# A change to a kernel

A Trainium2 kernel in raw Bass. Each change is traced through the code before it is run; then its result is given, and at the end why.

## The inputs

From the reference program:

~~~python
kernel_name = 'mk_prb_d2_jaxref_r8_7497d0'
~~~

The reference program's inputs, by name, type and shape:

~~~text
L0_attn_x: float32 [1, 2048, 128]
L0_attn_wq: float32 [1024, 128]
L0_attn_w_kv_down: float32 [64, 128]
L0_attn_w_k_up: float32 [1024, 64]
L0_attn_w_v_up: float32 [1024, 64]
L0_attn_wo: float32 [128, 1024]
L0_ffn_weight: float32 [128, 128]
L0_ffn_ln_gamma: float32 [128]
L0_ffn_ln_beta: float32 [128]
L1_attn_q_weight: float32 [128, 16, 8]
L1_attn_v_weight: float32 [128, 16, 8]
L1_attn_out_w: float32 [128, 128]
L1_attn_out_b: float32 [128]
L1_ffn_cn_w1: float32 [128, 128]
L1_ffn_cn_b1: float32 [128]
L1_ffn_cn_w2: float32 [128, 64]
L1_ffn_cn_b2: float32 [64]
L1_ffn_cn_w3: float32 [64, 32]
L1_ffn_cn_b3: float32 [32]
L1_ffn_cn_w4: float32 [32, 1]
L1_ffn_cn_b4: float32 [1]
L1_ffn_gc_w1: float32 [128, 64]
L1_ffn_gc_b1: float32 [64]
L1_ffn_gc_w2: float32 [64, 32]
L1_ffn_gc_b2: float32 [32]
L1_ffn_gc_w3: float32 [32, 1]
L1_ffn_gc_b3: float32 [1]
L1_ffn_adaptive_range: float32 [1]
~~~

## The kernel

This version passes the check below. Parts that the changes do not touch are left out, as marked.

~~~python
from contextlib import ExitStack
import concourse.bass as bass
from concourse import mybir
F32 = mybir.dt.float32
BF16 = mybir.dt.bfloat16
F16 = mybir.dt.float16
I32 = mybir.dt.int32
ALU = mybir.AluOpType
ACT = mybir.ActivationFunctionType
AX = mybir.AxisListType
P = 128
S = 2048
D = 128
H = 16
HD = 64
L = 64
PAIRS = H // 2
CH = 512
NCH = S // CH
NT = S // P
UNITS = sum((4 * c + 4) // 2 for c in range(NCH))
LAG = 3
# ... lines 23 to 28 stand in the diff
SUM_SCALE = 32.0
TWIST_SIGNS = (1.0, -1.0, -1.0, 1.0)
NEG = -1.0e30
LN_EPS, FFN_EPS, EPS, QB = 1e-5, 1e-3, 1e-5, 128.0
CYCLES = 3
UNIT = [(c, k) for c in range(NCH) for k in range(0, 4 * c + 4, 2)]
CHUNK_END = {u: c for u, (c, k) in enumerate(UNIT) if k == 4 * c + 2}
PIECES = [(t, k, min(CH, (t + 1) * P - k)) for t in range(NT) for k in range(0, (t + 1) * P, CH)]
# ... lines 37 to 47 stand in the diff
        e, p = divmod((w + AHEAD) * PER_SLOT, MAXES)
        return [(e, p + j) for j in range(PER_SLOT)] if e < 2 or more else []
    first, second, last = [], [], []
    for e, p in pieces(w - 1):
        if p in CHUNK_MAXED:
# ... lines 53 to 60 stand in the diff
            (last if kind == "sum" else first).append((kind, CHUNK_END[u], e))
    return first, second, last
def plan(slots, first, more):
    n, uses = first, {}
    for w in slots:
        uses[w] = []
        for place in works_of_slot(w, more):
            uses[w].append([(*use, n + j) for j, use in enumerate(place)])
            n += len(place)
# ... lines 70 to 76 stand in the diff
def pool_units(g):
    return g // SLOTS * len(POOL_UNITS) + sum(p < g % SLOTS for p in POOL_UNITS)
BODY = plan(range(START, SLOTS + START), 0, True)
LAST = plan(range(START, SLOTS + START), 0, False)
BEFORE = len(PROLOGUE) + len(in_order(plan(range(START), 0, True)))
FIRST = (len(in_order(BODY)) - BEFORE) % WORK_BANKS
PEELED = plan(range(START), FIRST + len(PROLOGUE), True)
FFN_AFTER = (13, 15, 17, 19)
# ... lines 85 to 91 stand in the diff
        def ps(name, shape):
            return ctx.enter_context(nc.psum_tensor(name, shape, F32))
        def sem(name):
            return ctx.enter_context(nc.semaphore(name))
        ST = ps("ST", [P, 3, CH])
        WK = ps("WK", [P, WORK_BANKS, CH])
        OU = ps("OU", [P, CH])
        RS = ps("RS", [P, CH])
        X = sb("X", [P, NT, D])
# ... lines 101 to 103 left out
        XH = sb("XH", [P, S], F16)
        XL = sb("XL", [P, S], F16)
        LT = sb("LT", [P, S], F16)
# ... lines 107 to 116 stand in the diff
        CO = sb("CO", [P, cols.shape[1]])
        RW = sb("RW", [1, rows.shape[1]])
        QS = sb("QS", [P, 2, S], F16)
        QM = sb("QM", [HD + 1, 2, S], F16)
        KK = sb("KK", [P, 2, S], F16)
        KL = sb("KL", [HD + 1, 2, S], F16)
        SG = sb("SG", [P, 4, S], F16)
        PR = sb("PR", [P, PBUF, 2, CH])
        PL = sb("PL", [P, PBUF, 2, CH], F16)
        SUMS = sb("SUMS", [P, 2, 2, CH])
        SUMH = sb("SUMH", [P, 2, 2, CH], F16)
# ... lines 128 to 138 left out
        AM = sb("AM", [P, 6])
        AMG = sb("AMG", [P, 6])
        EX = sb("EX", [P, 6])
        IV = sb("IV", [P, 6])
        SC = sb("SC", [P, 8])
# ... lines 144 to 146 left out
        IDH = sb("IDH", [P, P], F16)
        MK = sb("MK", [P, 2, P], BF16)
        SEL = sb("SEL", [P, 1])
        SELB = sb("SELB", [P, 1], BF16)
        EPSC = sb("EPSC", [P, 2])
# ... lines 152 to 159 stand in the diff
        ZT = XNT
# ... lines 161 to 166 stand in the diff
        S0 = XN[:, :, :].rearrange("p (c t) d -> p c (t d)", c=NCH)
        H3 = PR[:, 2, 1, :]
        TH = PL[:, :, :, :].bitcast(F32).rearrange("p b j n -> p b (j n)")
        B4 = (ST[:, 0, :], ST[:, 1, :], ST[:, 2, :], WK[:, 2, :])
# ... lines 171 to 174 left out
        NB = (WK[:, 0, :], WK[:, 1, :], OU[:, :], RS[:, :])
# ... lines 176 to 181 left out
        x_in, w_in, m_in = sem("x_in"), sem("w_in"), sem("m_in")
        t_in, g_in = sem("t_in"), sem("g_in")
        dve = sem("dve_chain")
        pool = sem("pool_chain")
        var_ready, std_ready = sem("var_ready"), sem("std_ready")
        xn_ready, xnt_ready, xt_copied = sem("xn_ready"), sem("xnt_ready"), sem("xt_copied")
        split_ready, am_ready, amg_ready = sem("split_ready"), sem("am_ready"), sem("amg_ready")
        iv_ready, wd_ready, w0_high, w0_ready = sem("iv_ready"), sem("wd_ready"), sem("w0_high"), sem("w0_ready")
        latt_ready, latt_high, latt_used = sem("latt_ready"), sem("latt_high"), sem("latt_used")
        lats_ready, lats_high, lats_used = sem("lats_ready"), sem("lats_high"), sem("lats_used")
        gg_ready, gg_scale, gg_high, gg_used = sem("gg_ready"), sem("gg_scale"), sem("gg_high"), sem("gg_used")
        w_scaled, w_high, w_low = sem("w_scaled"), sem("w_high"), sem("w_low")
        const_ready, kl_ready = sem("const_ready"), sem("kl_ready")
        rd2_ready, z_scaled = sem("rd2_ready"), sem("z_scaled")
        z_ready, zt_ready, zt_copied = sem("z_ready"), sem("zt_ready"), sem("zt_copied")
        zmax_ready, zmaxg_ready, wf_ready = sem("zmax_ready"), sem("zmaxg_ready"), sem("wf_ready")
        ffn_ready = sem("ffn_ready")
# ... lines 199 to 204 stand in the diff
        piece_done, mneg_ready, mparts_ready = sem("piece_done"), sem("mneg_ready"), sem("mparts_ready")
        mt_copied, mrow_stacked = sem("mt_copied"), [sem("mrow_stacked0"), sem("mrow_stacked1")]
        scores_ready, probs_ready = sem("scores_ready"), sem("probs_ready")
        low_probs, low_probs_pool = sem("low_probs"), sem("low_probs_pool")
        ou_copied, rs_copied, sums_high, sums_low = sem("ou_copied"), sem("rs_copied"), sem("sums_high"), sem("sums_low")
        unit_summed = sem("unit_summed")
        rl_ready, acc_ready = sem("rl_ready"), sem("acc_ready")
        x1_stats, x1_std, x1n, x1t, x1t_copied = (sem("x1_stats"), sem("x1_std"), sem("x1n"), sem("x1t"),
                                                  sem("x1t_copied"))
        m1_ready, m1_copied = sem("m1_ready"), sem("m1_copied")
        gc_mm, gc_act, gc_done = sem("gc_mm"), sem("gc_act"), sem("gc_done")
        layer1, layer2, layer3, layer4 = sem("layer1"), sem("layer2"), sem("layer3"), sem("layer4")
        h1_ready, h2_ready, h3_ready, th_ready = sem("h1_ready"), sem("h2_ready"), sem("h3_ready"), sem("th_ready")
        s0_ready = sem("s0_ready")
# ... lines 219 to 224 stand in the diff
            return (2 * (w % SLOTS) + j - 2 * START) % (2 * SLOTS) % 3
        def bank_read(kind, a, e, i):
            if kind == "rope":
                return rope_copied, i * ROPES + a + 1
            if kind == "max":
                return piece_done, i * (2 * MAXES) + e * MAXES + a + 1
            chunks = i * (2 * NCH) + e * NCH + a
            if kind == "mrow":
                return mt_copied, chunks + 1
            return (rl_ready, chunks + 1) if kind == "sum" else (acc_ready, chunks + NCH + 1)
        @block.sync
        def _(sp):
            sp.dma_start(X[:, :, :], x.rearrange("(t p) d -> p t d", p=P)).then_inc(x_in, 16)
# ... lines 238 to 248 stand in the diff
                sp.dma_start(WV[:, :, half, :], wv.rearrange("(h d) l -> d h l", d=HD)).then_inc(g_in, 16)
            sp.dma_start(WO[:, :, :], woT.rearrange("(h d) m -> d h m", d=HD)).then_inc(g_in, 16)
            def stack_q(slot, i, pair_):
                n = pair_ * (2 * NCH)
                q0 = slot * HD
                sp.wait_ge(high_ready, i * (2 * NCH) + (n + NCH))
                sp.wait_ge(low_ready, i * (2 * NCH) + (n + NCH))
                if pair_:
                    sp.wait_ge(scores_ready, 2 * (i * SLOTS + (slot + 1) * UNITS))
                sp.dma_start(QS[0:HD, slot, :], SG[q0:q0 + HD, 0, :]).then_inc(stacked[slot], 16)
                sp.dma_start(QS[HD:P, slot, :], SG[q0:q0 + HD, 1, :]).then_inc(stacked[slot], 16)
            def stack_k(slot, i, pair_):
                n, q0 = pair_ * (2 * NCH), slot * HD
                sp.wait_ge(high_ready, i * (2 * NCH) + (n + 2 * NCH))
                sp.dma_start(KK[0:HD, slot, :], SG[q0:q0 + HD, 2, :]).then_inc(stacked[slot], 16)
                sp.dma_start(KK[HD:P, slot, :], SG[q0:q0 + HD, 2, :]).then_inc(stacked[slot], 16)
                sp.dma_start(QM[0:HD, slot, :], SG[q0:q0 + HD, 0, :]).then_inc(stacked_low[slot], 16)
                sp.wait_ge(low_ready, i * (2 * NCH) + (n + 2 * NCH))
                sp.dma_start(KL[0:HD, slot, :], SG[q0:q0 + HD, 3, :]).then_inc(stacked_low[slot], 16)
            def mrow(i, e, c):
                sp.wait_ge(mt_copied, i * (2 * NCH) + e * NCH + c + 1)
                sp.dma_start(QM[HD:HD + 1, e % 2, c * CH:(c + 1) * CH], MT[:, c % 2, :]).then_inc(mrow_stacked[c % 2], 16)
            for slot in range(2):
                stack_q(slot, 0, 0)
                stack_k(slot, 0, 0)
# ... lines 274 to 283 stand in the diff
                    stack_k(0, i, 1)
                for e, c in ((1, 3),) + (((2, 0), (2, 1)) if more else ()):
                    mrow(i, e, c)
                if more:
# ... lines 288 to 290 left out
            with sp.Fori(0, PAIRS - 1) as i:
                pair(i, True)
            pair(PAIRS - 1, False)
            for n in range(CYCLES * NCH):
                c = n % NCH
                cs = slice(c * CH, (c + 1) * CH)
                if n < NCH:
                    sp.wait_ge(x1t_copied, c + 1)
                else:
                    sp.wait_ge(cn_out, n - NCH + 1)
# ... lines 301 to 304 left out
            for c in range(NCH):
                sp.wait_ge(y_done, c + 1)
                sp.dma_start(out.rearrange("(t p) d -> p t d", p=P)[:, 4 * c:4 * c + 4, :],
                             X[:, 4 * c:4 * c + 4, :]).then_inc(stored, 16)
            sp.wait_ge(stored, 16 * NCH)
        @block.tensor
        def _(pe):
# ... lines 312 to 353 left out
            def ffn(c):
# ... lines 355 to 358 left out
                    pe.wait_ge(acc_ready, c - 1)
                for t in range(4):
                    mm = pe.matmul(FFN_BANKS[c][:, t * P:(t + 1) * P],
# ... lines 362 to 373 stand in the diff
                    mm = pe.matmul(bank, w(WQL), XH[:, cs], start=False, stop=True)
                else:
                    pe.matmul(bank, w(WKH), LT[:, cs], start=True, stop=False)
                    mm = pe.matmul(bank, w(WKL), LT[:, cs], start=False, stop=True)
                mm.then_inc(rope_ready, 1)
            def max_piece(p, n, slot):
                t, k, w = PIECES[p]
                bank = WK[:, bank_of(n), 0:w]
# ... lines 382 to 384 left out
                if diagonal:
                    mm = pe.matmul(WK[:, bank_of(n), w - P:w], IDB[:, :], MK[:, 0, :], start=False, stop=True)
# ... lines 387 to 429 left out
            def sums(e, c, n):
                rows_ = HD if c == 0 else P
                for t in range(4):
                    for part in (SUMH, SUML):
                        mm = pe.matmul(WK[:, bank_of(n), t:t + 1], part[0:rows_, c % 2, 1, t * P:(t + 1) * P],
                                       SELB[0:rows_, :], start=part is SUMH, stop=part is SUML, skip_group_check=True)
                mm.then_inc(sum_ready, 1)
            def outs(e, c, n, i):
                at = bass.ds(i * (2 * D) + e * D, D) if not isinstance(i, int) else slice((2 * i + e) * D, (2 * i + e + 1) * D)
                for t in range(4):
                    o, ts = WK[:, bank_of(n), t * P:(t + 1) * P], slice(t * P, (t + 1) * P)
# ... lines 441 to 444 left out
            def pair(i, slots, more, before=None):
                units = i * SLOTS
                used = list(before or [])
                def work(kind, a, e, n):
                    if len(used) < WORK_BANKS:
                        was = in_order(BODY)[len(used) - WORK_BANKS:][0]
                        assert was[0] == "max" or was[:2] == ("sum", 0)
                        if was[0] == "sum":
                            pe.wait_ge(rl_ready, i * (2 * NCH) + 1)
                        pe.wait_ge(piece_done, i * (2 * MAXES) + PIECES_BEFORE)
                        pe.wait_ge(mt_copied, i * (2 * NCH) + ROWS_BEFORE)
                    else:
                        was, b, f = used[-WORK_BANKS][:3]
# ... lines 458 to 464 stand in the diff
                        if a == 0:
                            pe.wait_ge(stacked[e % 2], i * 64 + 64 * (e // 2 + 1))
                        max_piece(a, n, e % 2)
                    elif kind == "sum":
# ... lines 469 to 472 left out
                for w, (first, second, last) in slots.items():
                    g = w + LAG
                    made = g < SLOTS or more
                    for use in first:
                        work(*use)
# ... lines 478 to 496 left out
                    for use in last:
                        work(*use)
            pe.wait_ge(const_ready, 1)
            for n, (kind, a) in enumerate(PROLOGUE):
                if n >= WORK_BANKS:
                    was, b = PROLOGUE[n - WORK_BANKS]
                    pe.wait_ge({"rope": rope_product, "max": piece_done, "mrow": mt_copied}[was], b + 1)
                if kind == "rope":
                    if n == 0:
                        pe.wait_ge(w0_ready, 2)
# ... lines 507 to 519 stand in the diff
                    if a == 0:
                        pe.wait_ge(stacked[0], 64)
                    max_piece(a, n + FIRST, 0)
                    if a in FFN_AFTER:
                        ffn(FFN_AFTER.index(a))
# ... lines 525 to 542 left out
            pe.wait_ge(ou_copied, H * NCH)
            pe.wait_ge(rs_copied, H * NCH)
            pe.wait_ge(probs_ready, 2 * H * UNITS)
            pe.wait_ge(acc_ready, H * NCH + NCH)
            def layer_1(n):
                cs = slice(n % NCH * CH, (n % NCH + 1) * CH)
# ... lines 549 to 631 left out
        def _(v):
# ... lines 633 to 646 left out
            for t in range(NT):
                last = v.bn_stats(ST6[:, t, :], X[:, t, :])
# ... lines 649 to 654 left out
            for t in range(NT):
                v.tensor_scalar(XN[:, t, :], X[:, t, :], MV[:, t, 0:1], RD[:, t:t + 1],
                                ALU.subtract, ALU.mult).then_inc(xn_ready, 1)
            link(v.tensor_tensor(RD2[:, :], MV[:, :, 1], RD[:, :], ALU.mult))
# ... lines 659 to 667 stand in the diff
            v.tensor_copy(IDH[:, :], mat(IDENT))
            v.tensor_copy(MK[:, 0, :], mat(MASK_QK))
            v.tensor_copy(MK[:, 1, :], mat(MASK_KQ)).then_inc(const_ready, 1)
            def powers_of_two(a, b):
# ... lines 672 to 674 left out
                return v.reciprocal(IV[:, a:b], EX[:, a:b])
# ... lines 676 to 678 left out
            v.tensor_scalar(WT[:, 0:P], mat(WD2), IV[:, 1:2], None, ALU.mult).then_inc(wd_ready, 1)
            v.wait_ge(m1_ready, 1)
            v.tensor_tensor(M1[:, 0, :], RS[:, 0:D], mat(BLK), ALU.mult).then_inc(m1_copied, 1)
            for c in range(NCH):
                cs = slice(c * CH, (c + 1) * CH)
                v.wait_ge(xt_copied, c + 1)
# ... lines 685 to 692 stand in the diff
                v.tensor_tensor(LT[L:P, cs], B4[c][L:P, :], LT[L:P, cs], ALU.subtract).then_inc(latt_used, 1)
            v.wait_ge(m1_ready, 2)
            v.tensor_copy(M1[:, 1, :], RS[:, 0:D]).then_inc(m1_copied, 1)
            link(v.tensor_scalar(SC[:, 1:2], EX[:, 0:1], EX[:, 1:2], HD ** -0.5, ALU.mult, ALU.mult))
            v.tensor_scalar(SC[:, 0:1], SC[:, 1:2], EX[:, 2:3], None, ALU.mult)
            def z_part_1():
                v.wait_ge(zt_copied, NCH)
                v.tensor_reduce(AM[:, 0:1], ZT[:, :], AX.X, ALU.max, apply_absolute_value=True)\
                    .then_inc(zmax_ready, 1)
            def z_part_2():
                v.wait_ge(zmaxg_ready, 1)
                link(v.reciprocal(SC[:, 2:3], AMG[:, 0:1]))
                link(v.tensor_scalar(SC[:, 2:3], SC[:, 2:3], QB, None, ALU.mult))
                link(v.tensor_scalar(ZT[:, :], ZT[:, :], SC[:, 2:3], QB - EPS, ALU.mult, ALU.min))
                v.tensor_scalar(ZT[:, :], ZT[:, :], EPS - QB, None, ALU.max).then_inc(z_ready, 1)
            def other_weights():
# ... lines 709 to 711 left out
                v.tensor_reduce(AM[:, 5:6], mat(W_FFN), AX.X, ALU.add, apply_absolute_value=True).then_inc(am_ready, 1)
            def scales():
                v.wait_ge(amg_ready, 3)
                link(powers_of_two(3, 5))
                v.tensor_scalar(SC[:, 6:7], IV[:, 3:4], IV[:, 4:5], None, ALU.mult).then_inc(gg_scale, 1)
# ... lines 717 to 724 left out
                v.tensor_scalar(WT[:, P:2 * P], WT[:, P:2 * P], -12582912.0, None, ALU.add).then_inc(wf_ready, 1)
                link(v.tensor_scalar(SC[:, 5:6], AMG[:, 0:1], SC[:, 3:4], 1.0 / QB, ALU.mult, ALU.mult))
            def gg_lows():
                for q in range(4):
                    at = slice(q * CH, (q + 1) * CH)
                    v.wait_ge(gg_high, q + 1)
                    v.scalar_tensor_tensor(out=GGL[:, at], in0=GG_BANKS[q], scalar=SC[:, 6:7], in1=GGH[:, at],
                                           op0=ALU.mult, op1=ALU.subtract).then_inc(gg_used, 1)
            def add_ffn(c):
                if c == 0:
                    v.wait_ge(low_ready, 2 * NCH)
                v.wait_ge(ffn_ready, c + 1)
                v.scalar_tensor_tensor(out=ACC[:, 4 * c:4 * c + 4, :].rearrange("p t d -> p (t d)"),
                                       in0=FFN_BANKS[c], scalar=SC[:, 5:6],
                                       in1=X[:, 4 * c:4 * c + 4, :].rearrange("p t d -> p (t d)"),
                                       op0=ALU.mult, op1=ALU.add).then_inc(acc_ready, 1)
# ... lines 741 to 747 left out
            def mneg(c, i, e):
# ... lines 749 to 758 left out
                v.tensor_scalar(MM[:, c % 2, :], best, -1.0 / MSHIFT, None, ALU.mult).then_inc(mparts_ready, 1)
            def mrow_copy(c, n, chunks):
                v.wait_ge(mrow_ready, chunks + 1)
                v.tensor_copy(MT[:, c % 2, :], WK[:, bank_of(n), :].bitcast(F16)[0:4, 0:P]).then_inc(mt_copied, 1)
            def low_of(g, units):
# ... lines 764 to 766 left out
                if k0 < 4 * c:
                    last = v.tensor_tensor(PL[:, b, :, :], PR[:, b, :, :], PH[:, b, :, :], ALU.subtract)
                else:
                    for j in range(2):
                        n0 = (k0 + j - 4 * c) * P
                        last = v.tensor_tensor(PL[:, b, j, n0:CH], PR[:, b, j, n0:CH], PH[:, b, j, n0:CH],
                                               ALU.subtract)
                last.then_inc(low_probs, 1)
            def recip(c, n, chunks):
                v.wait_ge(sum_ready, chunks + 1)
                v.reciprocal(RL[:, c % 2, :], WK[:, bank_of(n), 0:4]).then_inc(rl_ready, 1)
            def add_out(c, n, chunks):
# ... lines 779 to 781 left out
                for t in range(4):
                    a = ACC[:, 4 * c + t, :]
                    last = v.scalar_tensor_tensor(out=a, in0=WK[:, bank_of(n), t * P:(t + 1) * P],
# ... lines 785 to 805 left out
            def stats(c):
                v.wait_ge(acc_ready, (H - 1) * NCH + c + 1 + NCH)
# ... lines 808 to 813 left out
            def pair(i, slots, more):
                for w, (first, second, last) in slots.items():
# ... lines 816 to 820 left out
                    for kind, c, e, _ in first:
                        if kind == "out" and e == 1 and not more and c < NCH - 1:
                            stats(c)
            for n, (kind, a) in enumerate(PROLOGUE, FIRST):
                if kind == "rope":
                    k, c, swapped = a // 2, a // 2 % NCH, a % 2
                    v.wait_ge(rope_ready, a + 1)
                    if k >= 2 and swapped == 0:
                        v.wait_ge(low_ready, k - 1)
                    v.tensor_tensor(RB0[:, k % 2, swapped, :], WK[:, bank_of(n), :],
                                    (COS, SIN)[swapped][:, c * CH:(c + 1) * CH], ALU.mult)\
                        .then_inc(rope_product, 1)
                    if swapped:
                        v.wait_ge(rope_product, a + 1)
                        v.tensor_tensor(RB0[:, k % 2, 0, :], RB0[:, k % 2, 0, :], RB0[:, k % 2, 1, :], ALU.add)\
                            .then_inc(rope_summed, 1)
# ... lines 837 to 843 stand in the diff
                        for g in range(2):
                            v.wait_ge(lats_high, g + 1)
                            v.tensor_tensor(LS[:, 8 * g:8 * g + 8, 1, :],
                                            LATS_BANKS[g][:, :].rearrange("p (t l) -> p t l", l=L),
                                            LS[:, 8 * g:8 * g + 8, 0, :], ALU.subtract).then_inc(lats_used, 1)
                elif kind == "max":
# ... lines 850 to 854 left out
                    if a - 2 in FFN_AFTER:
                        add_ffn(FFN_AFTER.index(a - 2))
# ... lines 857 to 868 left out
            for t in range(NT):
                v.tensor_scalar(XN[:, t, :], ACC[:, t, :], MV[:, t, 0:1], RD[:, t:t + 1],
                                ALU.subtract, ALU.mult).then_inc(x1n, 1)
# ... lines 872 to 878 left out
            v.tensor_scalar(TC[:, 4:5], TC[:, 9:10], 1.0 / S, None, ALU.mult).then_inc(gc_done, 1)
# ... lines 880 to 884 left out
            for cyc in range(CYCLES):
                for c in range(NCH):
                    cs = slice(c * CH, (c + 1) * CH)
# ... lines 888 to 895 left out
                for c in range(NCH):
                    cs = slice(c * CH, (c + 1) * CH)
                    v.wait_ge(th_ready, cyc * NCH + c + 1)
                    prod = v.tensor_tensor(TH[:, c, :], TH[:, c, :], TW[:, cs], ALU.mult)
                    if cyc < CYCLES - 1:
                        link(prod)
                        v.tensor_tensor(COS[:, cs], S0[:, c, :], TH[:, c, :], ALU.add).then_inc(cn_out, 1)
                    else:
                        prod.then_inc(cn_out, 1)
            for c in range(NCH):
                v.wait_ge(y_ready, c + 1)
                v.tensor_tensor(X[:, 4 * c:4 * c + 4, :].rearrange("p t d -> p (t d)"),
                                ACC[:, 4 * c:4 * c + 4, :].rearrange("p t d -> p (t d)"),
                                B4[c], ALU.add).then_inc(y_done, 1)
        @block.scalar
        def _(act):
# ... lines 912 to 915 left out
            for c in range(NCH):
                act.wait_ge(xnt_ready, c + 1)
                act.activation(XNT[:, c * CH:(c + 1) * CH], B4[c], ACT.Copy)
# ... lines 919 to 925 stand in the diff
            def high(k, n, rb=RB):
                kind, c = divmod(k, NCH)
                act.wait_ge(rope_summed, n + 1)
                act.activation(SG[:, 2 * kind, c * CH:(c + 1) * CH], rb[:, k % 2, 0, :], ACT.Copy).then_inc(high_ready, 1)
            def probs(g, units):
                c, k0 = UNIT[g % UNITS]
                act.wait_ge(unit_summed, units + g + 1)
                for j in range(2):
                    n0 = max(0, k0 + j - 4 * c) * P
                    act.wait_ge(scores_ready, 2 * (units + g) + j + 1)
                    act.activation(PR[:, g % PBUF, j, n0:CH], ST[:, scores_bank(g - LAG, j), n0:CH], ACT.Exp,
                                   scale=SC[:, 0:1]).then_inc(probs_ready, 1)
            def copy_chunk(e, c, w, i):
                act.wait_ge(unit_summed, i * SLOTS + PBUF + w + 1)
                if not isinstance(i, int) or i > 0 or c >= 2:
                    act.wait_ge(acc_ready, i * (2 * NCH) + e * NCH + c - 1 + NCH)
                n = i * (2 * NCH) + e * NCH + c + 1
                act.activation(SUMS[:, c % 2, 0, :], OU[:, :], ACT.Copy, scale=1.0 / SUM_SCALE).then_inc(ou_copied, 1)
                act.activation(SUMS[:, c % 2, 1, :], RS[:, :], ACT.Copy).then_inc(rs_copied, 1)
# ... lines 945 to 957 stand in the diff
                                act.wait_ge(stacked[slot], i * 64 + 64)
                                act.wait_ge(stacked_low[slot], i * 32 + 32)
                        high(k, i * (2 * NCH) + 2 * NCH + k)
                    for kind, a, e, n in second:
                        if kind == "rope":
                            rope_copy(a, n, i)
                    if w + LAG < SLOTS or more:
                        probs(w + LAG, i * SLOTS)
                    e, u = divmod(w, UNITS)
                    if u in CHUNK_END and (w < SLOTS or more):
                        copy_chunk(e, CHUNK_END[u], w, i)
            for k in range(2 * NCH):
                high(k, k, RB0)
                if k == NCH:
                    for g in range(2):
                        act.wait_ge(lats_ready, g + 1)
                        act.activation(LS[:, 8 * g:8 * g + 8, 0, :],
                                       LATS_BANKS[g][:, :].rearrange("p (t l) -> p t l", l=L), ACT.Copy)\
                            .then_inc(lats_high, 1)
            act.wait_ge(split_ready, NCH)
            for c in range(NCH):
                act.wait_ge(zt_ready, c + 1)
                act.activation(ZT[:, c * CH:(c + 1) * CH], ZT_BANKS[c], ACT.Identity, bias=CO[:, BETA:BETA + 1],
# ... lines 981 to 993 stand in the diff
            with act.Fori(0, PAIRS - 1) as i:
                pair(i, BODY, True)
            pair(PAIRS - 1, LAST, False)
# ... lines 997 to 999 left out
            for c in range(NCH):
                act.wait_ge(x1t, c + 1)
                act.activation(XNT[:, c * CH:(c + 1) * CH], B4[c], ACT.Copy)\
# ... lines 1003 to 1005 left out
            for cyc in range(CYCLES):
# ... lines 1007 to 1026 left out
                for c in range(NCH):
# ... lines 1028 to 1030 left out
                    act.activation(TH[:, c, :], NB[c], ACT.Tanh, bias=TC[:, 10:11], scale=0.5).then_inc(th_ready, 1)
        @block.gpsimd
        def _(pool):
            pool.memset(KL[HD:HD + 1, :, :], MSHIFT).then_inc(kl_ready, 1)
            pool.wait_ge(kl_ready, 1)
            pool.wait_ge(am_ready, 1)
            pool.partition_all_reduce(AMG[:, 0:3], AM[:, 0:3], P, bass.bass_isa.ReduceOp.max).then_inc(amg_ready, 1)
# ... lines 1038 to 1040 left out
            for t in range(NT):
                last = pool.tensor_scalar(Z[:, t, :], XN[:, t, :], RD2[:, t:t + 1], None, ALU.mult)
            last.then_inc(z_scaled, 1)
            def rotated(k):
                kind, c = divmod(k, NCH)
                return 2 * kind, slice(c * CH, (c + 1) * CH)
            def add(k, n):
                pool.wait_ge(rope_product, n * 2 + 2)
                pool.tensor_tensor(RB[:, k % 2, 0, :], RB[:, k % 2, 0, :], RB[:, k % 2, 1, :], ALU.add).then_inc(rope_summed, 1)
            def low(k, n, rb=RB):
                part, cs = rotated(k)
                pool.wait_ge(high_ready, n + 1)
                pool.tensor_tensor(SG[:, part + 1, cs], rb[:, k % 2, 0, :], SG[:, part, cs], ALU.subtract)\
                    .then_inc(low_ready, 1)
            for k in range(2 * NCH):
# ... lines 1056 to 1062 stand in the diff
            pool.partition_all_reduce(AMG[:, 3:5], AM[:, 3:5], P, bass.bass_isa.ReduceOp.max).then_inc(amg_ready, 1)
            pool.partition_all_reduce(AMG[:, 5:6], AM[:, 5:6], P, bass.bass_isa.ReduceOp.add).then_inc(amg_ready, 1)
            pool.wait_ge(amg_ready, 3)
            scale_weights(0)
            pool.wait_ge(w_scaled, 1)
            pool.wait_ge(zmax_ready, 1)
            pool.partition_all_reduce(AMG[:, 0:1], AM[:, 0:1], P, bass.bass_isa.ReduceOp.max)\
                .then_inc(zmaxg_ready, 1)
# ... lines 1071 to 1080 stand in the diff
                pool.wait_ge(probs_ready, 2 * (units + g + 1))
                pool.tensor_tensor(PL[:, g % PBUF, :, :], PR[:, g % PBUF, :, :], PH[:, g % PBUF, :, :], ALU.subtract)\
                    .then_inc(low_probs_pool, 1)
            def pair(i, slots, more):
                for w, (first, second, last) in slots.items():
                    if (w + 2 < SLOTS or more) and (w + 2) % SLOTS in POOL_UNITS:
                        low_of(w + 2, i * SLOTS)
                    e, u = divmod(w - 1, UNITS)
                    if u in CHUNK_END and w > 0 and (w - 1 < SLOTS or more):
                        c = CHUNK_END[u]
# ... lines 1091 to 1111 stand in the diff
            pair(PAIRS - 1, LAST, False)
def causal(transposed):
    import numpy as np
    m = np.triu(np.full((P, P), NEG, np.float32), 1)
    return m.T if transposed else m
def rotary():
    import numpy as np
    inv = (1.0 / np.float32(10000.0) ** (np.arange(0, HD, 2, dtype=np.float32) / np.float32(HD))).astype(np.float32)
    ang = (np.arange(S, dtype=np.float32)[None, :] * inv[:, None]).astype(np.float64)
    cos, sin = np.cos(ang).astype(np.float32), np.sin(ang).astype(np.float32)
    return np.concatenate([cos] * 4), np.concatenate([-sin, sin] * 2)
def kernel(**inputs):
    import numpy as np
    import concourse.bacc as bacc
# ... lines 1126 to 1133 stand in the diff
        full[:a.shape[0], :a.shape[1]] = a
        return full
    q1, v1 = (g[f"L1_attn_{n}_weight"].reshape(D, D) for n in "qv")
    wd = g["L0_attn_w_kv_down"].T
    blocks = np.kron(np.eye(H, dtype=np.float32), np.full((D // H, D // H), (D // H) ** -0.5, np.float32))
    c, z = "L1_ffn_cn_", "L1_ffn_gc_"
    mats = [np.eye(P, dtype=np.float32), np.concatenate([wd, wd], 1), g["L0_ffn_weight"],
            causal(False), causal(True),
            q1, q1.T, v1, g["L1_attn_out_w"].T, blocks,
            g[c + "w1"], g[c + "w2"], np.concatenate([g[c + "w3"]] * 2), np.broadcast_to(np.concatenate([g[c + "w4"]] * 4), (P, P)),
            g[z + "w1"], g[z + "w2"], np.broadcast_to(g[z + "w3"], (32, P))]
    vecs = [g[c + "b1"], np.tile(g[c + "b2"], 2), np.tile(g[c + "b3"], 4), np.broadcast_to(g[c + "b4"], (P,)),
            g[z + "b1"], g[z + "b2"], np.broadcast_to(g[z + "b3"], (P,)),
            np.broadcast_to(g["L1_ffn_adaptive_range"], (P,)), np.repeat(TWIST_SIGNS, P // 4),
            g["L0_ffn_ln_gamma"], g["L0_ffn_ln_beta"]]
    cols = np.zeros((P, len(vecs)), np.float32)
    for n, vec in enumerate(vecs):
        cols[:vec.size, n] = vec
# ... lines 1152 to 1158 stand in the diff
    nc = bacc.Bacc("TRN2", target_bir_lowering=False, num_devices=1)
    arrays = {k: np.ascontiguousarray(a) for k, a in arrays.items()}
    args = {k: nc.dram_tensor(k, a.shape, mb.dt.from_np(a.dtype), kind="ExternalInput").ap()
            for k, a in arrays.items()}
    args["out"] = nc.dram_tensor("out", (S, D), F32, kind="ExternalOutput").ap()
    build(nc, **args)
    r = run(nc, [arrays], core_ids=[0])
    return np.asarray(r.results[0]["out"]).reshape(1, S, D)
~~~

## The check

Each version is built for the chip and then run in the instruction-level simulator with its race detector on. The run must end, and the outputs must be finite and agree with the reference within bounds. A version can fail by a data race, a semaphore race, a deadlock, NaN or inf, wrong values, a read of memory that it has not written, or a refusal by the build. The simulator fills memory that was never written with NaN and refuses most reads of bytes that still belong to an earlier tile. The race detector takes semaphore waits and drains, with what follows from them, as order. Queue order serves between TensorE's matmuls and transposes, except in the row-tile case below; on another engine it does not order a compute instruction's write after an earlier compute instruction's read, whatever the distance. It also counts as data races, when nothing orders them, two engines on one PSUM bank and 32-partition quadrant, reads included; two matmuls from different row tiles of one tiling mode into one bank and quadrant; and two Pool instructions in which different Q7 cores both read or both write the same 16 partitions, the cores being counted from each operand's start partition. A wait on an engine's compute instruction covers its earlier compute instructions. Most reads of SBUF or PSUM bytes last written under another tensor's name are refused, padding included.

## Change 1, to the kernel above

~~~diff
--- before.py
+++ after.py
@@ -23,6 +23,7 @@
 WORK_BANKS = 3
 POOL_UNITS = (26, 28, 32, 34, 36)
 HIGH_LAG = 3
+WCOLS = (PAIRS + 1) * P
 PBUF = 4
 RA_BUFS = 4
 MSHIFT = 2048.0
@@ -37,11 +38,11 @@
 MAXES = len(PIECES)
 PER_SLOT = 2
 AHEAD = 13
-ROPES = 4 * NCH
-ROPE_FIRST = 5
+ROPES = 2 * NCH
 SUM_LAG, OUT_LAG = 3, 4
 SLOTS = 2 * UNITS
 START = 5
+ROPE_SLOTS = tuple(START + 3 * k // 2 for k in range(ROPES))
 CHUNK_MAXED = {max(p for p, (t, _, _) in enumerate(PIECES) if t // 4 == c): c for c in range(NCH)}
 def works_of_slot(w, more):
     def pieces(w):
@@ -53,8 +54,8 @@
             first.append(("mrow", CHUNK_MAXED[p], e))
     for (e, p), place in zip(pieces(w), (first, second)):
         place.append(("max", p, e))
-    if more and 0 <= w - ROPE_FIRST < ROPES:
-        second.append(("rope", w - ROPE_FIRST, 2))
+    if more and w in ROPE_SLOTS:
+        second.append(("rope", ROPE_SLOTS.index(w), 2))
     for lag, kind in ((SUM_LAG, "sum"), (OUT_LAG, "out")):
         e, u = divmod(w - lag, UNITS)
         if e >= 0 and (e < 2 or more) and u in CHUNK_END:
@@ -70,7 +71,7 @@
     return uses
 def in_order(uses):
     return [use for w in uses for place in uses[w] for use in place]
-PROLOGUE = [("rope", r) for r in range(ROPES)]
+PROLOGUE = [("rope", r) for r in range(2 * ROPES)]
 for _p in range(AHEAD * PER_SLOT):
     PROLOGUE += [("max", _p)] + ([("mrow", CHUNK_MAXED[_p])] if _p in CHUNK_MAXED else [])
 POOL_LOWS = [{g - UNITS * e for g in POOL_UNITS if g // UNITS == e} for e in range(2)]
@@ -85,7 +86,7 @@
 SCORES_AFTER = 21
 PIECES_BEFORE = (START + AHEAD) * PER_SLOT
 ROWS_BEFORE = sum(kind == "mrow" for kind, *_ in PROLOGUE + in_order(PEELED))
-def build(nc, x, wqT, wqpT, wkT, wkpT, wv, woT, mats, cols, rows, cosT, sinT, out):
+def build(nc, x, wqT, wkT, wv, woT, mats, cols, rows, cosT, sinT, out):
     with ExitStack() as ctx:
         def sb(name, shape, dt=F32):
             return ctx.enter_context(nc.sbuf_tensor(name, shape, dt))
@@ -107,10 +108,10 @@
         LS = sb("LS", [P, NT, 2, L], F16)
         COS = sb("COS", [P, S])
         SIN = sb("SIN", [P, S])
-        WQH = sb("WQH", [P, 2, H * HD], F16)
-        WQL = sb("WQL", [P, 2, H * HD], F16)
-        WKH = sb("WKH", [P, 2, H * HD], F16)
-        WKL = sb("WKL", [P, 2, H * HD], F16)
+        WQH = sb("WQH", [P, WCOLS], F16)
+        WQL = sb("WQL", [P, WCOLS], F16)
+        WKH = sb("WKH", [P, WCOLS], F16)
+        WKL = sb("WKL", [P, WCOLS], F16)
         GGH = sb("GGH", [P, H * D], F16)
         GGL = sb("GGL", [P, H * D], BF16)
         MA = sb("MA", [P, mats.shape[1]])
@@ -152,8 +153,8 @@
         WT = sb("WT", [P, 2 * D])
         M1 = sb("M1", [P, 2, D])
         RAW = PR[:, :, :, :].rearrange("p b j n -> p (b j n)")
-        WQ = RAW[:, 0:2 * H * HD].rearrange("p (a n) -> p a n", a=2)
-        WKU = RAW[:, 2 * H * HD:4 * H * HD].rearrange("p (a n) -> p a n", a=2)
+        WQ = RAW[:, 0:WCOLS]
+        WKU = RAW[:, WCOLS:2 * WCOLS]
         WV = SUMS[0:HD, :, :, :].rearrange("p b s n -> p (b s n)").rearrange("p (h a l) -> p h a l", h=H, a=2)
         WO = PL[0:HD, :, :, :].bitcast(F32).rearrange("p b j n -> p (b j n)").rearrange("p (h m) -> p h m", h=H)
         Z = XN
@@ -161,6 +162,7 @@
         RA = XN[:, :, :].rearrange("p (b t) d -> p b (t d)", b=RA_BUFS)
         RB = XNT[:, :].rearrange("p (b j n) -> p b j n", b=2, j=2)
         RB0 = ACC[:, :, :].rearrange("p (b j t) d -> p b j (t d)", b=2, j=2)
+        RSW = X[:, :, :].rearrange("p (b t) d -> p b (t d)", b=RA_BUFS)
         TW = SG[:, 0:2, :].bitcast(F32).rearrange("p a n -> p (a n)")
         H1 = PR[:, :, 0, :]
         H2 = PR[:, 0:2, 1, :]
@@ -199,6 +201,7 @@
         rope_ready, max_ready, mrow_ready = sem("rope_ready"), sem("max_ready"), sem("mrow_ready")
         sum_ready, out_ready = sem("sum_ready"), sem("out_ready")
         rope_copied, rope_product, rope_summed = sem("rope_copied"), sem("rope_product"), sem("rope_summed")
+        halves_swapped = [sem(f"halves_swapped{b}") for b in range(RA_BUFS)]
         high_ready, low_ready = sem("high_ready"), sem("low_ready")
         stacked = [sem("slot0_stacked"), sem("slot1_stacked")]
         stacked_low = [sem("slot0_low_stacked"), sem("slot1_low_stacked")]
@@ -219,6 +222,8 @@
         swapped_in, cn_out = [sem(f"swapped_in{c}") for c in range(NCH)], sem("cn_out")
         y_ready, y_done, stored = sem("y_ready"), sem("y_done"), sem("stored")
         block = ctx.enter_context(nc.Block())
+        def first_blocks(w):
+            return w[:, :].rearrange("p (b n) -> p b n", n=P)[:, ::PAIRS, :]
         def bank_of(n):
             return n % WORK_BANKS
         def scores_bank(w, j):
@@ -238,11 +243,9 @@
             sp.dma_start(MA[:, :], mats).then_inc(m_in, 16)
             sp.dma_start(CO[:, :], cols).then_inc(m_in, 16)
             sp.dma_start(RW[:, :], rows).then_inc(m_in, 16)
-            sp.dma_start(WQ[:, 0, :], wqT).then_inc(w_in, 16)
-            sp.dma_start(WQ[:, 1, :], wqpT).then_inc(w_in, 16)
+            sp.dma_start(WQ[:, :], wqT).then_inc(w_in, 16)
             for half in range(2):
-                sp.dma_start(WKU[half * L:half * L + L, 0, :], wkT).then_inc(w_in, 16)
-                sp.dma_start(WKU[half * L:half * L + L, 1, :], wkpT).then_inc(w_in, 16)
+                sp.dma_start(WKU[half * L:half * L + L, :], wkT).then_inc(w_in, 16)
             sp.dma_start(COS[:, :], cosT).then_inc(t_in, 16)
             sp.dma_start(SIN[:, :], sinT).then_inc(t_in, 16)
             for half in range(2):
@@ -274,10 +277,20 @@
             mrow(0, 0, 0)
             mrow(0, 0, 1)
             mrow(0, 0, 2)
+            def swap(i, k):
+                sp.wait_ge(rope_copied, i * ROPES + k + 1)
+                b = k % RA_BUFS
+                for q in range(4):
+                    to, of = q * (HD // 2), (q ^ 1) * (HD // 2)
+                    sp.dma_start(RSW[to:to + HD // 2, b, :], RA[of:of + HD // 2, b, :]).then_inc(halves_swapped[b], 16)
             def pair(i, more):
-                for e, c in ((0, 3), (1, 0), (1, 1)):
+                for (e, c), swaps in (((0, 3), (0, 1)), ((1, 0), (2, 3)), ((1, 1), (4, 5))):
+                    for k in swaps if more else ():
+                        swap(i, k)
                     mrow(i, e, c)
                 if more:
+                    swap(i, 6)
+                    swap(i, 7)
                     stack_q(0, i, 1)
                 mrow(i, 1, 2)
                 if more:
@@ -362,12 +375,11 @@
                                    ZT[:, (4 * c + t) * P:(4 * c + t + 1) * P], WT[:, P:2 * P],
                                    start=True, stop=True, skip_group_check=True)
                 mm.then_inc(ffn_ready, 1)
-            def rope(r, n, pair_):
-                kind, c, swapped = r // (2 * NCH), r // 2 % NCH, r % 2
+            def rope(kind, c, n, block_):
                 bank = WK[:, bank_of(n), :]
                 cs = slice(c * CH, (c + 1) * CH)
                 def w(t):
-                    return t[:, swapped, 0:P] if isinstance(pair_, int) and pair_ == 0 else t[:, swapped, bass.ds(pair_ * P, P)]
+                    return t[:, block_ * P:block_ * P + P] if isinstance(block_, int) else t[:, bass.ds(block_ * P, P)]
                 if kind == 0:
                     pe.matmul(bank, w(WQH), XH[:, cs], start=True, stop=False)
                     pe.matmul(bank, w(WQH), XL[:, cs], start=False, stop=False)
@@ -458,7 +470,7 @@
                         pe.wait_ge(*((rope_product, b + 1) if f is None else bank_read(was, b, f, i)))
                     used.append((kind, a, e))
                     if kind == "rope":
-                        rope(a, n, i + 1)
+                        rope(a // NCH, a % NCH, n, i + 1)
                     elif kind == "mrow":
                         mrow(a, n, i * (2 * NCH) + e * NCH + a)
                     elif kind == "max":
@@ -507,13 +519,13 @@
                     if bank_of(n + FIRST) == 2:
                         pe.wait_ge(latt_used, NCH)
                     pe.wait_ge(split_ready, a // 2 % NCH + 1)
-                    rope(a, n + FIRST, 0)
+                    rope(a // (2 * NCH), a // 2 % NCH, n + FIRST, a % 2 * PAIRS)
                     if a == NCH:
                         pe.wait_ge(m1_copied, 2)
                         pe.matmul(RS[:, 0:D], mat(Q1T), M1[:, 1, :], start=True, stop=True).then_inc(m1_ready, 1)
                     if a == 2 * NCH - 1:
                         latent_by_token()
-                    if a == ROPES - 1:
+                    if a == 2 * ROPES - 1:
                         ffn_transposes()
                         latent_to_model()
                 elif kind == "max":
@@ -659,9 +671,9 @@
             v.tensor_tensor(RD2[:, :], RD2[:, :], RD[:, :], ALU.mult).then_inc(var_ready, 1)
             v.wait_ge(m_in, 48)
             v.tensor_reduce(AM[:, 1:2], mat(WD2), AX.X, ALU.max, apply_absolute_value=True)
-            v.wait_ge(w_in, 96)
-            v.tensor_reduce(AM[:, 0:1], WQ[:, 0, :], AX.X, ALU.max, apply_absolute_value=True)
-            v.tensor_reduce(AM[:, 2:3], WKU[:, 0, :], AX.X, ALU.max, apply_absolute_value=True).then_inc(am_ready, 1)
+            v.wait_ge(w_in, 48)
+            v.tensor_reduce(AM[:, 0:1], WQ[:, :], AX.X, ALU.max, apply_absolute_value=True)
+            v.tensor_reduce(AM[:, 2:3], WKU[:, :], AX.X, ALU.max, apply_absolute_value=True).then_inc(am_ready, 1)
             v.wait_ge(std_ready, 2)
             v.reciprocal(RD2[:, :], SD[:, :]).then_inc(rd2_ready, 1)
             v.tensor_copy(IDB[:, :], mat(IDENT))
@@ -685,8 +697,8 @@
                 v.tensor_tensor(XL[:, cs], XNT[:, cs], XH[:, cs], ALU.subtract).then_inc(split_ready, 1)
             for k, (raw, hi, lo) in enumerate(((WQ, WQH, WQL), (WKU, WKH, WKL))):
                 v.wait_ge(w0_high, k + 1)
-                v.scalar_tensor_tensor(out=lo[:, :, 0:P], in0=raw[:, :, 0:P], scalar=IV[:, 2 * k:2 * k + 1],
-                                       in1=hi[:, :, 0:P], op0=ALU.mult, op1=ALU.subtract).then_inc(w0_ready, 1)
+                v.scalar_tensor_tensor(out=first_blocks(lo), in0=first_blocks(raw), scalar=IV[:, 2 * k:2 * k + 1],
+                                       in1=first_blocks(hi), op0=ALU.mult, op1=ALU.subtract).then_inc(w0_ready, 1)
             for c in range(NCH):
                 cs = slice(c * CH, (c + 1) * CH)
                 v.wait_ge(latt_high, c + 1)
@@ -837,7 +849,7 @@
                     if a == NCH + 1:
                         v.wait_ge(m1_ready, 3)
                         v.tensor_copy(M1[:, 0, :], RS[:, 0:D]).then_inc(m1_copied, 1)
-                    if a == ROPES - 1:
+                    if a == 2 * ROPES - 1:
                         other_weights()
                         z_part_1()
                     if a == 3 * NCH - 1:
@@ -919,7 +931,8 @@
                 act.activation(XH[:, c * CH:(c + 1) * CH], B4[c], ACT.Copy).then_inc(xt_copied, 1)
             act.wait_ge(iv_ready, 1)
             for k, (raw, hi) in enumerate(((WQ, WQH), (WKU, WKH))):
-                act.activation(hi[:, :, 0:P], raw[:, :, 0:P], ACT.Copy, scale=IV[:, 2 * k:2 * k + 1]).then_inc(w0_high, 1)
+                act.activation(first_blocks(hi), first_blocks(raw), ACT.Copy, scale=IV[:, 2 * k:2 * k + 1])\
+                    .then_inc(w0_high, 1)
             for c in range(NCH):
                 act.wait_ge(latt_ready, c + 1)
                 act.activation(LT[:, c * CH:(c + 1) * CH], B4[c], ACT.Copy).then_inc(latt_high, 1)
@@ -945,13 +958,13 @@
                 act.wait_ge(ou_copied, n)
                 act.wait_ge(rs_copied, n)
                 act.activation(SUMH[:, c % 2, :, :], SUMS[:, c % 2, :, :], ACT.Copy).then_inc(sums_high, 1)
-            def rope_copy(r, n, i):
-                act.wait_ge(rope_ready, i * ROPES + ROPES + r + 1)
-                act.wait_ge(rope_product, i * ROPES + ROPES + r - RA_BUFS + 1)
-                act.activation(RA[:, r % RA_BUFS, :], WK[:, bank_of(n), :], ACT.Copy).then_inc(rope_copied, 1)
+            def rope_copy(k, n, i):
+                act.wait_ge(rope_ready, i * ROPES + 2 * ROPES + k + 1)
+                act.wait_ge(rope_product, i * (2 * ROPES) + 2 * ROPES + 2 * (k - RA_BUFS) + 2)
+                act.activation(RA[:, k % RA_BUFS, :], WK[:, bank_of(n), :], ACT.Copy).then_inc(rope_copied, 1)
             def pair(i, slots, more):
                 for w, (first, second, last) in slots.items():
-                    k, odd = divmod(w - ROPE_FIRST - HIGH_LAG, 2)
+                    k, odd = divmod(w - START - HIGH_LAG, 2)
                     if more and not odd and 0 <= k < 2 * NCH:
                         if k == 0:
                             for slot in range(2):
@@ -981,13 +994,12 @@
                                scale=CO[:, GAMMA:GAMMA + 1]).then_inc(zt_copied, 1)
             for k, (raw, hi) in enumerate(((WQ, WQH), (WKU, WKH))):
                 act.wait_ge(w_scaled, k + 1)
-                for j in range(2):
-                    act.activation(hi[:, j, P:H * HD], raw[:, j, P:H * HD], ACT.Copy).then_inc(w_high, 1)
+                act.activation(hi[:, P:H * HD], raw[:, P:H * HD], ACT.Copy).then_inc(w_high, 1)
             act.wait_ge(gg_scale, 1)
             for q in range(4):
                 act.wait_ge(gg_ready, q + 1)
                 act.activation(GGH[:, q * CH:(q + 1) * CH], GG_BANKS[q], ACT.Copy, scale=SC[:, 6:7]).then_inc(gg_high, 1)
-            act.wait_ge(w_low, 4)
+            act.wait_ge(w_low, 2)
             for g in range(LAG):
                 probs(g, 0)
             pair(0, PEELED, True)
@@ -1056,7 +1068,7 @@
                 low(k, k, RB0)
             def scale_weights(k):
                 raw = (WQ, WKU)[k]
-                pool.tensor_scalar(raw[:, :, P:H * HD], raw[:, :, P:H * HD], IV[:, 2 * k:2 * k + 1], None, ALU.mult)\
+                pool.tensor_scalar(raw[:, P:H * HD], raw[:, P:H * HD], IV[:, 2 * k:2 * k + 1], None, ALU.mult)\
                     .then_inc(w_scaled, 1)
             pool.wait_ge(low_ready, 2 * NCH)
             pool.wait_ge(am_ready, 2)
@@ -1071,10 +1083,8 @@
             pool.wait_ge(zmaxg_ready, 1)
             scale_weights(1)
             for k, (raw, hi, lo) in enumerate(((WQ, WQH, WQL), (WKU, WKH, WKL))):
-                for j in range(2):
-                    pool.wait_ge(w_high, 2 * k + j + 1)
-                    pool.tensor_tensor(lo[:, j, P:H * HD], raw[:, j, P:H * HD], hi[:, j, P:H * HD], ALU.subtract)\
-                        .then_inc(w_low, 1)
+                pool.wait_ge(w_high, k + 1)
+                pool.tensor_tensor(lo[:, P:H * HD], raw[:, P:H * HD], hi[:, P:H * HD], ALU.subtract).then_inc(w_low, 1)
             def low_of(g, units):
                 c, k0 = UNIT[g % UNITS]
                 assert k0 < 4 * c
@@ -1091,21 +1101,22 @@
                         pool.wait_ge(sums_high, i * (2 * NCH) + e * NCH + c + 1)
                         pool.tensor_tensor(SUML[:, c % 2, :, :], SUMS[:, c % 2, :, :], SUMH[:, c % 2, :, :],
                                            ALU.subtract).then_inc(sums_low, 1)
-                    for kind, r, e, n in second:
-                        if kind == "rope":
-                            k, j = divmod(r, 2)
-                            part, cs = rotated(k)
-                            m = i * (2 * NCH) + 2 * NCH + k
-                            pool.wait_ge(low_ready, m - 1)
-                            pool.wait_ge(rope_copied, i * ROPES + r + 1)
-                            pool.tensor_tensor(RB[:, k % 2, j, :], RA[:, r % RA_BUFS, :], (COS, SIN)[j][:, cs],
-                                               ALU.mult).then_inc(rope_product, 1)
-                            if j == 1:
-                                add(k, m)
-                                if k:
-                                    low(k - 1, m - 1)
-                            if r == ROPES - 1:
-                                low(k, m)
+                    k, odd = divmod(w - START - 1, 2)
+                    if more and not odd and 0 <= k < ROPES:
+                        m = i * ROPES + ROPES + k
+                        part, cs = rotated(k)
+                        b = k % RA_BUFS
+                        pool.wait_ge(low_ready, m - 1)
+                        pool.wait_ge(rope_copied, i * ROPES + k + 1)
+                        pool.tensor_tensor(RB[:, k % 2, 0, :], RA[:, b, :], COS[:, cs], ALU.mult).then_inc(rope_product, 1)
+                        pool.wait_ge(halves_swapped[b], i * (64 * ROPES // RA_BUFS) + 64 * (k // RA_BUFS) + 64)
+                        pool.tensor_tensor(RB[:, k % 2, 1, :], RSW[:, b, :], SIN[:, cs], ALU.mult)\
+                            .then_inc(rope_product, 1)
+                        add(k, m)
+                        if k:
+                            low(k - 1, m - 1)
+                        if k == ROPES - 1:
+                            low(k, m)
             pair(0, PEELED, True)
             with pool.Fori(0, PAIRS - 1) as i:
                 pair(i, BODY, True)
@@ -1126,8 +1137,9 @@
     from concourse import mybir as mb
     from concourse.bass_utils import run_bass_kernel_spmd as run
     g = {k: np.asarray(v) for k, v in inputs.items()}
-    def swapped(w):
-        return w.reshape(H, 2, HD // 2, -1)[:, ::-1].reshape(H * HD, -1)
+    def with_swapped(w):
+        swapped = w[:P].reshape(2, 2, HD // 2, -1)[:, ::-1].reshape(P, -1)
+        return np.concatenate([w, swapped]).T
     def wide(a):
         a = a if a.ndim == 2 else a[None, :]
         full = np.zeros((P, D), np.float32)
@@ -1152,7 +1164,7 @@
     cos, sin = rotary()
     wq, wk = g["L0_attn_wq"], g["L0_attn_w_k_up"]
     arrays = dict(
-        x=g["L0_attn_x"][0], wqT=wq.T, wqpT=swapped(wq).T, wkT=wk.T, wkpT=swapped(wk).T,
+        x=g["L0_attn_x"][0], wqT=with_swapped(wq), wkT=with_swapped(wk),
         wv=g["L0_attn_w_v_up"], woT=g["L0_attn_wo"].T, mats=np.concatenate([wide(m) for m in mats], 1),
         cols=cols, rows=np.concatenate([g["L1_attn_out_b"], np.ones(P, np.float32)])[None, :],
         cosT=cos, sinT=sin)
~~~

### Trace

1. Hunks in diff order:
- Constants: `WCOLS` = 9*128 = 1152; `ROPES` 16 becomes 8; `ROPE_SLOTS` replaces `ROPE_FIRST`; the list that gives `n` its WK bank gets shorter.
- `PROLOGUE`: `2 * ROPES` = 16 ropes, as before.
- Weights: WQH/WQL/WKH/WKL become `[P, 1152]`; WQ and WKU are views of RAW (PR).
- `RSW`: a view of X, four buffers of 512 columns.
- `halves_swapped[0..3]`: new semaphores. `first_blocks`: columns 0:128 and 1024:1152.
- SP: three weight DMAs (w_in 48); `swap` copies RA to RSW by 32-partition quarters.
- PE: `rope(kind, c, n, block_)`. DVE: reduces, first-block lows, `2 * ROPES - 1`.
- ACT: first-block highs, `w_high`, `w_low` 2, `rope_copy` counts.
- Pool: `scale_weights`, lows, and rope products from RA and RSW.
- Host: `with_swapped`, arrays.

2. Weights. `w_in` gets 16 + 2*16 = 48, matching `v.wait_ge(w_in, 48)`. RAW holds 4*2*512 = 4096 columns and 2304 are used. ACT writes hi blocks 0 and 8, while `P:H * HD` covers 128:1024, so all 1152 columns are written. `w_high` gets one per k against `k + 1`; `w_low` gets 2 against 2. The wider AM reduce sees only permuted repeats of the first 128 outputs, so the maximum is unchanged. Counts close.

3. Schedule. UNITS = 2+4+6+8 = 20, SLOTS = 40. `ROPE_SLOTS` = 5, 6, 8, 9, 11, 12, 14, 15, none inside PEELED (slots 0..4). Pool handles k at slot 6+2k, the slots of the old odd ropes, and ACT's `high` at 8+2k. ACT copies k no later than Pool needs it.

4. Does `rope_copy` keep RA safe from the swap DMA still reading it? k=4, i=0 waits `rope_product` 16+0+2 = 18, the second product of k=0. That product waited `halves_swapped[0]` >= 64, all four DMAs in full. For k=0, i=1 the wait is 32-8+2 = 26, pair 0's k=4. RSW reuse follows through `rope_copied`, since ACT's copy came after that product. Per pair each semaphore rises 2*64 = 128 = `64 * ROPES // RA_BUFS`. The next swap on a semaphore cannot issue before the previous wait was met, so its increments cannot stand in.

5. First use of RSW over X: `add_ffn` reads X on DVE, the last at a = 21. PE's first body work waits `piece_done` 36, which follows on DVE; then rope_ready, rope_copied, swap. Ordered. The output writes X much later, after all pairs. No fault here.

6. Could SP's queue block? mrow slots in a body: 7, 9, 13, 19, 27, 29, 33, 39. SP order is swaps 0,1 (slots 5,6), mrow 7, swaps 2,3 (8,9), mrow 9, swaps 4,5 (11,12), mrow 13, swaps 6,7 (14,15), stack_q. That tracks slot order. Pool's `low(7)` at slot 20 waits for ACT's slot 22; ACT's printed waits in slots 20 and 21 do not ask for that low, and Pool's SUML work for slot 20 comes before the rope part. No cycle appears.

7. Fewer ropes also change bank rotation. Is BODY's length still consistent with `bank_of(n) = n % 3`, with n restarting at 0? Body slots 5..44: maxes 2*40 = 80; mrows 8; sums, w-3 in 2..41, at units 5, 11, 19, 21, 25, 31, 39, 41: 8; outs, w-4 in 1..40: 8. Total 104 plus ropes. Before: 104+16 = 120, 120 % 3 = 0. After: 104+8 = 112, 112 % 3 = 1.

8. PROLOGUE = 16+26+3 = 45, PEELED = 10 maxes + 1 sum (slot 4) = 11, BEFORE = 56. `FIRST` = (112-56) % 3 = 2. The peeled part's last item then has n = 2+55 = 57, bank 0. A body's last item has n = 111, bank 0 too. `FIRST` makes these ends agree with each other, but the next body begins at n = 0, again bank 0.

9. Which item is last? Slot 44: first = [max], second = [max], last = [sum 0], so items 109, 110, 111 are max (bank 1), max (bank 2), sum 0 (bank 0). The peeled slot 4 ends likewise. The assert on `was` passes: max, max, ("sum", 0).

10. Does PE wait for that sum's reader before rewriting bank 0? Body item 0 is slot 5's first max, piece 36, t=15, k=0, 512 wide: it writes `WK[:, 0, 0:512]`. In `work`, `len(used)` is 0, so `was = in_order(BODY)[-3]` is a max. Only `piece_done >= i*80 + 36` and `mt_copied` are waited; `rl_ready` is waited only at item 2, where `was` is the sum, but that item writes bank 2. Under 120 items the sum had bank 2, so that wait matched.

11. Could something else close it? DVE's reader is `v.reciprocal(RL[:, c % 2, :], WK[:, bank_of(n), 0:4])`, which waits `sum_ready` and increments `rl_ready`. Piece 36's increment belongs to slot 44's (or slot 4's) second max. Its matmul is issued before the sum, so that count does not show the reciprocal done. The reciprocal waits for the sum matmul, and the next matmuls on PE in program order are this max. If the omitted call passes `before`, `used[-3]` is still the max, not the sum. Lines 382-384 of `max_piece` are left out, but the bank waits are kept in `work`.

12. So TensorE writes bank 0, all partitions, while VectorE reads columns 0:4 of it, with no semaphore between them. The Trainium skill's PSUM page says two engines on one bank and quadrant at once collide, and asks for a semaphore guard by bank. Values would also break, since the max can replace the sums before the reciprocal reads them.

13. Remaining: prologue banks shift with FIRST = 2, and n=0 lands on bank 2, where `latt_used` is waited. Items 1 and 2 rewrite banks 1 and 2, whose old readers are maxes covered by `piece_done`.

14. Weighing: weights, swaps and counts close. The unguarded bank 0 reuse stands at the boundary into the first looped body and each later one, on every schedule. Wrong values would be secondary. The forecast is a data race on WK bank 0 between the first max of a body and the reciprocal of the preceding sum.

Verdict before the run: it fails with a data race (chance of passing: 6 in 100).

### Result

The version failed with a data race.

~~~text
PsumBankConflict: PSUM bank conflict (core 0): DVE READ(WK) and the earlier PE WRITE(WK) both use PSUM bank 3, partitions 0-31, and nothing orders them: the earlier instruction is PE instruction #270 and engine DVE is only synchronized with PE instructions through #269.
Prior Instruction I-698 :  PE Matmult wait:S[mt_copied]>=R[PE_tmp_695] out=[dt.float32@WK_set:[[1536, 128], [1, 512]]] in=[dt.float16@KK_set:[[4096, 128], [1, 512]], dt.float16@QS_set+1920:[[4096, 128], [1, 128]]] start_tensor_calc=True stop_tensor_calc=True tile_size=(128, 128) tile_position=(0, 0)  update:S[max_ready]++1
Current Instruction I-3794 : DVE Reciprocal wait:S[sum_ready]>=1 out=[dt.float32@RL_set:[[8, 128], [1, 4]]] in=[dt.float32@WK_set:[[1536, 128], [1, 4]]]  update:S[rl_ready]++1
~~~

## Trying a fix

Steps 8 to 12 found this fault. PE instruction #270 is slot 5's max at `QS_set+1920`, whose waits end with `mt_copied`; DVE's `Reciprocal` reads WK bank 0, PSUM bank 3, ordered through #269 only. The repair must wait for each bank's actual last reader.

~~~diff
--- before.py
+++ after.py
@@ -460,5 +460,5 @@
                 def work(kind, a, e, n):
                     if len(used) < WORK_BANKS:
-                        was = in_order(BODY)[len(used) - WORK_BANKS:][0]
+                        was = [use for use in in_order(BODY) if bank_of(use[3]) == bank_of(n)][-1]
                         assert was[0] == "max" or was[:2] == ("sum", 0)
                         if was[0] == "sum":
~~~

The last items have n = 109, 110 and 111, in banks 1, 2 and 0. Item 0 now selects the sum and waits for `rl_ready` at `i * (2 * NCH) + 1`, before bank 0 is rewritten; items 1 and 2 select maxes, covered by `piece_done`. The reciprocal needs no later PE work, so a deadlock looks unlikely. The remaining risk is a second fault in the swap path or left-out lines; the traced counts close, so passing is favoured. Chance of passing: 85 in 100.

The patched version passed the check.

The run confirms that the wait closes the reported conflict and that no further fault shows in the simulator; the patched version was not run on a chip. The patch cures the fault: work 0 now waits for the sum's reader before it rewrites the bank. It moves the `rl_ready` wait at the boundary from work 2 to work 0 and keeps the whole change.

## Why change 1 failed

The Trainium skill's PSUM page asks for a semaphore guard by bank between two engines. `used[-WORK_BANKS]` and the boundary's `[len(used) - WORK_BANKS:][0]` both pick by position, which names the same bank only while the works count through without a break. Before the change 120 % 3 = 0 kept that true across the restart at n = 0. By that page an overlap on a chip raises PSUM_COLLISION and corrupts reads; the max could also replace the sums first (not run).

The trace in hindsight. The forecast was right. Steps 7 to 10 decided it, and their counts hold: 45 prologue works, 11 peeled, 104 body works besides the ropes.

Step 11 says that piece 36's increment belongs to slot 44's or slot 4's second max. That max is piece 35, whose increment is the 36th and meets the wait; piece 36 is the new write itself. The forecast does not depend on it. Step 11's remark on `before` is conditional, since PE's calls of `pair` are left out; the `mt_copied` wait in the message fits the branch that the trace used.

The message shows only the boundary into the first looped body. The later ones in step 14 follow from the code. The patched version's pass agrees, in the simulator, with step 6's finding of no cycle and with step 4's semaphore counts.

To carry over. When a change alters how many works rotate through a fixed set of PSUM banks, recompute the length modulo the bank count, and check that the guard at each loop boundary waits for the reader of the bank actually reused.
